# A change to a kernel

A Trainium2 kernel in raw Bass. Each change is traced through the code before it is run; then its result is given, and at the end why.

## The inputs

From the reference program:

~~~python
kernel_name = 'mk_adj_preln_d2_adj_r2_b048bf'
_drawn_inputs = setup_inputs
def setup_inputs(seed: int=0):
    np.random.seed(seed)
    _w = jnp.asarray
    def _rec_inputs():
        import jax
        import jax.numpy as jnp
        _gk = jax.random.key(seed)
        x = -0.0002928 + 1 * jax.random.normal(jax.random.fold_in(_gk, 1), (2048, 256), jnp.float32)
        _a = jax.random.bernoulli(jax.random.fold_in(_gk, 2), 0.000976562, (2048, 2048))
        _a = jnp.logical_or(_a, jnp.swapaxes(_a, -1, -2))
        _a = jnp.logical_or(_a, jnp.eye(2048, dtype=bool))
        _af = _a.astype(jnp.float32)
        _af = _af * jax.random.uniform(jax.random.fold_in(_gk, 3), (2048, 2048), jnp.float32, 0.05, 0.00012207)
        adj = _af
        return (x, adj)
    x, adj = _rec_inputs()
    def _L0_gnn_setup():
        import jax, jax.numpy as jnp
        import numpy as np
        N = 4096
        INPUT_DIM = 256
        HIDDEN_DIM = 128
        def gcn_layer(adj, x, w):
            return jax.nn.relu(adj @ (x @ w))
        key = jax.random.key(seed)
        ks = jax.random.split(key, 8)
        scale = 0.05
        X = jax.random.normal(ks[0], (N, INPUT_DIM), dtype=jnp.float32)
        adj_ = jax.random.uniform(ks[1], (N, N), dtype=jnp.float32) / N
        dims = [(INPUT_DIM, HIDDEN_DIM), (HIDDEN_DIM, HIDDEN_DIM), (HIDDEN_DIM, HIDDEN_DIM // 2), (HIDDEN_DIM // 2, HIDDEN_DIM), (HIDDEN_DIM, HIDDEN_DIM), (HIDDEN_DIM, INPUT_DIM)]
        Ws = [jax.random.normal(ks[2 + i], d, dtype=jnp.float32) * scale for i, d in enumerate(dims)]
        return {'X': X, 'adj_': adj_, 'W1': Ws[0], 'W2': Ws[1], 'W3': Ws[2], 'W4': Ws[3], 'W5': Ws[4], 'W6': Ws[5]}
    _L0_gnn_all = _L0_gnn_setup()
    _L0_gnn_in = {k: v for k, v in _L0_gnn_all.items() if k in ('W1', 'W2', 'W3', 'W4', 'W5', 'W6')}
    del _L0_gnn_all
    def _L1_gnn_setup():
        import jax, jax.numpy as jnp
        import numpy as np
        N = 4096
        IN_F = 256
        OUT_F = 256
        key = jax.random.key(seed)
        k1, k2, k3 = jax.random.split(key, 3)
        x = jax.random.normal(k1, (N, IN_F), dtype=jnp.float32)
        adj = jax.random.uniform(k2, (N, N), dtype=jnp.float32)
        W = jax.random.normal(k3, (IN_F, OUT_F), dtype=jnp.float32) * 0.1
        return {'x': x, 'adj': adj, 'W': W}
    _L1_gnn_all = _L1_gnn_setup()
    _L1_gnn_in = {k: v for k, v in _L1_gnn_all.items() if k in ('W',)}
    del _L1_gnn_all
    return {'x': x, 'adj': adj, 'L0_gnn_W1': _L0_gnn_in['W1'], 'L0_gnn_W2': _L0_gnn_in['W2'], 'L0_gnn_W3': _L0_gnn_in['W3'], 'L0_gnn_W4': _L0_gnn_in['W4'], 'L0_gnn_W5': _L0_gnn_in['W5'], 'L0_gnn_W6': _L0_gnn_in['W6'], 'L1_gnn_W': _L1_gnn_in['W']}
def setup_inputs(seed=0):
    import zlib
    import numpy as np
    out = dict(_drawn_inputs(seed))
    spreads = {}
    factors = {'L0_gnn_W1': 8.0,
     'L0_gnn_W2': 8.0,
     'L0_gnn_W3': 8.0,
     'L0_gnn_W4': 8.0,
     'L0_gnn_W5': 8.0,
     'L0_gnn_W6': 8.0}
    for name, (base, spread) in spreads.items():
        noise = np.random.default_rng([zlib.crc32(name.encode()), seed]).standard_normal(out[name].shape)
        drawn = base * np.exp(spread * noise) if base else spread * noise
        out[name] = jnp.asarray(drawn.astype(out[name].dtype))
    for name, factor in factors.items():
        out[name] = (out[name] * factor).astype(out[name].dtype)
    return out
~~~

## The kernel

This version passes the check below. Parts that the changes do not touch are left out, as marked.

~~~python
from contextlib import ExitStack
import concourse.bass as bass
from concourse import mybir
P = 128
F32 = mybir.dt.float32
F16 = mybir.dt.float16
BF16 = mybir.dt.bfloat16
I32 = mybir.dt.int32
ALU = mybir.AluOpType
ACT = mybir.ActivationFunctionType
AX = mybir.AxisListType
RMAX = bass.bass_isa.ReduceOp.max
EXPONENT = 0x7F800000
MIRROR = 0x7F000000
TINY = 1e-30
R_SLACK = 1.02
TO_HALF = 2.0 ** -14
EPS = 1e-5
W3_ROOM = 2.0 ** 10
T4_ROOM = 2.0 ** -6
W4_ROOM = 2.0 ** 5
W5_ROOM = 2.0 ** 13
ONE_BIT = 2.0 ** 23 + 1.0
def adjacency_net(nc, x, adj, adj_t, w1, w2, w3, w4, w5, w6, w7, out):
    N, D = x.shape
    NC = N // P
    H = w1.shape[1]
    Q = w3.shape[1]
    IT = 512
    G = N // IT
    CG = IT // P
    LN_BOUND = float(D) ** 0.5
# ... lines 33 to 35 left out
    with ExitStack() as ctx:
        def sb(name, shape, dt):
            return ctx.enter_context(nc.sbuf_tensor(name, shape, dt))
        def sem(name):
            return ctx.enter_context(nc.semaphore(name))
        at_hi = sb("at_hi", [P, NC, N], F16)
        at_lo = sb("at_lo", [P, NC, N], F16)
        ring = sb("ring", [P, CG, N], F32)
        xs = sb("xs", [P, NC, D], F32)
        z_hi = sb("z_hi", [P, 2, NC, P], F16)
        z_lo = sb("z_lo", [P, 2, NC, P], F16)
        wts = sb("wts", [P, 5 * P + Q], F32)
        w6s = sb("w6s", [P, D], F32)
        w7s = sb("w7s", [P, 2, D], F32)
        zT = sb("zT", [P, IT], F32)
        eye = sb("eye", [P, P], F32)
        eyeb = sb("eyeb", [P, P], BF16)
        onesb = sb("onesb", [P, P], BF16)
        tabrow = sb("tabrow", [P, N], BF16)
        eye2 = sb("eye2", [P, Q], F16)
        ones = sb("ones", [P, P], F32)
        stat = sb("stat", [P, CG, 6], F32)
        mv = sb("mv", [P, NC, 2], F32)
        var = sb("var", [P, NC], F32)
        half = sb("half", [P, NC], F32)
        rstd = sb("rstd", [P, NC], F32)
        nbias = sb("nbias", [P, NC], F32)
        rowsum = sb("rowsum", [P, NC], F32)
        colk = sb("colk", [P, NC], F32)
# ... lines 65 to 68 left out
        degree = sb("degree", [P, NC], F32)
        ainv = sb("ainv", [P, NC], F32)
        ascale = sb("ascale", [P, NC], F32)
        cnorm = sb("cnorm", [P, 8], F32)
        R = sb("R", [P, 1], F32)
        K = sb("K", [P, 8], F32)
# ... lines 75 to 104 left out
        spare = sb("spare", [P, CG], F32)
        W1 = wts[:, 0:2 * P].rearrange("p (h n) -> p h n", h=2)
        W2 = wts[:, 2 * P:3 * P]
        W3 = wts[:, 3 * P:3 * P + Q]
        W5 = wts[:, 3 * P + Q:4 * P + Q]
        W4 = wts[:, 4 * P + Q:5 * P + Q]
        def flat(t, i, dt):
            return t[:, i, :, :].rearrange("p c f -> p (c f)").bitcast(dt)
        h_c = [flat(t, 1, F32).rearrange("p (c f) -> p c f", c=CG) for t in (z_hi, z_lo)]
        z1_h = [flat(t, 0, F32).rearrange("p (c f) -> p c f", c=NC // 2) for t in (z_hi, z_lo)]
        abs_h = [flat(t, 1, BF16) for t in (z_hi, z_lo)]
        hT = at_hi[:, :, N - IT:N].bitcast(F32)
        diag = w7s[:, :, :].bitcast(BF16)
        absw = at_lo[:, NC - 1, 0:3 * P + Q].bitcast(BF16)
        slot3 = ring[:, 3, :].bitcast(F16)
        again = (ring[:, 0, :], ring[:, 2, :])
        w7_halves = slot3[:, 0:4 * D].rearrange("p (s h n) -> p s h n", s=2, h=2)
        w6_halves = slot3[:, 4 * D:6 * D].rearrange("p (s n) -> p s n", s=2)
        x6 = ring[:, 0, 0:CG * D].rearrange("p (c f) -> p c f", c=CG)
        pT = ring[:, 1, 0:IT]
        gsrc = (pT, zT[:, :])
        gT = slot3[:, 6 * D:6 * D + 4 * IT].rearrange("p (h s n) -> p h s n", h=2, s=2)
        tH = gT[:, 0]
        mH = gT[:, 1]
        w45_halves = slot3[:, 6 * D + 4 * IT:6 * D + 4 * IT + 4 * P].rearrange("p (w s n) -> p w s n", w=2, s=2)
# ... lines 130 to 134 left out
        def abs_of(c):
            if c in (NC - 4, NC - 3):
                return abs_h[c % 2]
            return at_lo[:, c + CG if c < NC - CG else 2 * NC - 3 - c, :].bitcast(BF16)
        def z1_of(c):
            return z1_h[c // (NC // 2)][:, c % (NC // 2), :]
        acc = ctx.enter_context(nc.psum_tensor("acc", [P, G * IT], F32))
        work = ctx.enter_context(nc.psum_tensor("work", [P, G, IT], F32))
        work01 = work[:, 0:2, :].rearrange("p b n -> p (b n)")
        work2 = work01.rearrange("p (c f) -> p c f", c=CG)
        last4 = [acc[:, 2 * IT:2 * IT + D], acc[:, 3 * IT:3 * IT + D], work[:, 2, 0:D], work[:, 3, 0:D]]
        pieces = ((0, 1), (1, 2), (2, 4), (4, 8), (8, 12), (12, 16))
        x_in = [sem(f"x_in{p}") for p in range(len(pieces) - 1)]
# ... lines 148 to 152 left out
        consts = sem("consts")
        eyes = sem("eyes")
        absw_done = sem("absw_done")
        norm_mm = sem("norm_mm")
# ... lines 157 to 159 left out
        ln_var = sem("ln_var")
        ln_pow = sem("ln_pow")
        ln_ready = sem("ln_ready")
        xm_done = sem("xm_done")
        hT_mm = sem("hT_mm")
        hT_done = sem("hT_done")
        z1_mm = sem("z1_mm")
        z1_ready = sem("z1_ready")
        l1_mm = sem("l1_mm")
        r_mm = sem("r_mm")
        red_done = sem("red_done")
        redm_done = sem("redm_done")
        diag_ready = sem("diag_ready")
        tab_mm = sem("tab_mm")
        tab_ready = sem("tab_ready")
        z_mm = sem("z_mm")
        z_act = sem("z_act")
        z_split = sem("z_split")
        abs_done = sem("abs_done")
        a_scale = sem("a_scale")
        a_hi = sem("a_hi")
        a_lo = sem("a_lo")
        acc_done = sem("acc_done")
        t_ready = sem("t_ready")
        z_scale = sem("z_scale")
        zmax_done = sem("zmax_done")
        gmax_done = sem("gmax_done")
# ... lines 187 to 210 left out
        W_LOADS = 5
        TAB_BANK = (0, 1, 0, 1)
        block = ctx.enter_context(nc.Block())
        @block.sync
        def _(sp):
            def load_x(p):
                a, b = (0, pieces[1][1]) if p == 0 else pieces[p + 1]
                sp.dma_start(xs[:, a:b, :], x_v[:, a:b, :]).then_inc(x_in[p], 16)
            def load_columns(c):
                sp.dma_start(ring[:, c % CG, :], adj_t[c * P:(c + 1) * P, :]).then_inc(row_in[c % CG], 16)
            load_x(0)
            sp.dma_start(W1, w1.rearrange("(h p) n -> p h n", p=P)).then_inc(w_first, 16)
            sp.dma_start(ring[:, 0, 0:N // 2], adj_t[0:P, 0:N // 2]).then_inc(left_in, 16)
            sp.dma_start(ring[:, 0, N // 2:N], adj_t[0:P, N // 2:N]).then_inc(row_in[0], 16)
            load_x(1)
            load_columns(1)
            load_x(2)
            load_columns(2)
            for dst, src in ((W2, w2), (W3, w3), (W5, w5), (W4[0:Q, :], w4), (W4[Q:P, :], w4)):
                sp.dma_start(dst, src).then_inc(w_in, 16)
            load_columns(3)
            load_x(3)
            load_x(4)
            sp.dma_start(w6s[:, :], w6).then_inc(w_late, 16)
            for c in range(CG, NC):
                sp.wait_ge(l1_mm, c - CG + 1)
                sp.wait_ge(a_lo, c - CG + 1)
                load_columns(c)
            sp.wait_ge(tab_mm, G)
            sp.dma_start(w7s[:, :, :], w7.rearrange("(h p) n -> p h n", p=P)).then_inc(w_late, 16)
            sp.wait_ge(acc_done, G)
            sp.wait_ge(a_lo, NC)
            for b in range(NC):
                if b >= 2:
                    sp.wait_ge(deg_row, b - 1)
                sp.dma_start(again[b % 2], adj[b * P:(b + 1) * P, :]).then_inc(again_in[b % 2], 16)
            stores = [CG * g for g in range(G)] + [NC - 2, NC - 1, NC]
            for c, d in zip(stores, stores[1:]):
                sp.wait_ge(o_done, d)
                sp.dma_start(out_v[:, c:d, :], xs[:, c:d, :]).then_inc(stored, 16)
            sp.wait_ge(stored, 16 * (len(stores) - 1))
        @block.gpsimd
        def _(pool):
            nc.gpsimd.memset(half[:, :], -0.5).then_inc(consts, 1)
            nc.gpsimd.memset(ones[:, :], 1.0).then_inc(consts, 1)
            nc.gpsimd.memset(eye[:, :], 0.0).then_inc(pool_step, 1)
            pool.wait_ge(pool_step, 1)
            nc.gpsimd.affine_select(out=eye[:, :], in_=eye[:, :], compare_op=ALU.not_equal, fill=1.0, base=0,
                                    pattern=[[-1, P]], channel_multiplier=1).then_inc(consts, 1)
            nc.gpsimd.memset(mirror[:, :], MIRROR).then_inc(consts, 1)
            pool.wait_ge(consts, 4)
            pool_steps = [1]
            def pool_then(ins):
                pool_steps[0] += 1
                ins.then_inc(pool_step, 1)
                pool.wait_ge(pool_step, pool_steps[0])
            def deviations(p):
                a, b = pieces[p]
                pool.wait_ge(ln_var, p + 1)
                nc.gpsimd.tensor_tensor(rstd[:, a:b], var[:, a:b], half[:, a:b], ALU.pow).then_inc(ln_pow, 1)
            def column_scale(c):
                c = slice(c, c + 1)
                pool.wait_ge(abs_done, c.stop)
                nc.gpsimd.tensor_scalar(colz[:, c], rowsum[:, c], TINY, TO_HALF, ALU.max, ALU.mult)
                pool_then(nc.gpsimd.tensor_scalar(colk[:, c], rowsum[:, c], TINY, TO_HALF * ONE_BIT, ALU.max, ALU.mult))
                pool_then(nc.gpsimd.tensor_tensor(colz[:, c], colk[:, c], colz[:, c], ALU.subtract))
                pool_then(nc.gpsimd.tensor_tensor(ainv[:, c], colk[:, c], colz[:, c], ALU.subtract))
                nc.gpsimd.tensor_tensor(ascale[:, c].bitcast(I32), mirror[:, :], ainv[:, c].bitcast(I32),
                                        ALU.subtract).then_inc(a_scale, 1)
            deviations(0)
            deviations(1)
# ... lines 282 to 307 left out
        def _(act):
            def hT_copy(p):
                a, b = pieces[p]
                act.wait_ge(hT_mm, p + 1)
                nc.scalar.activation(hT[:, a:b, :], work01[:, 0:(b - a) * D].rearrange("p (c f) -> p c f", c=b - a),
                                     ACT.Copy).then_inc(hT_done, 1)
            def column_sums(c):
                if c == 0:
                    act.wait_ge(left_in, 16)
                act.wait_ge(row_in[c % CG], 16 * (c // CG) + 16)
                if c >= NC - 2:
                    act.wait_ge(r_mm, 3)
                nc.scalar.activation(abs_of(c), ring[:, c % CG, :], ACT.Abs,
                                     accum_out=rowsum[:, c:c + 1]).then_inc(abs_done, 1)
            def high_halves(c):
                act.wait_ge(a_scale, c + 1)
                act.wait_ge(z1_mm, [k for k, (a, b) in enumerate(pieces) if a <= c < b][0] + 1)
                nc.scalar.activation(at_hi[:, c, :], ring[:, c % CG, :], ACT.Copy,
                                     scale=ascale[:, c:c + 1]).then_inc(a_hi, 1)
            def tab_copy(g):
                act.wait_ge(tab_mm, g + 1)
                nc.scalar.activation(tabrow[:, g * IT:(g + 1) * IT], work[:, TAB_BANK[g], :],
                                     ACT.Copy).then_inc(tab_ready, 1)
            hT_copy(0)
            hT_copy(1)
            column_sums(0)
            for c in range(NC - 1):
                column_sums(c + 1)
                if c == 0:
                    hT_copy(2)
                if c == 1:
                    hT_copy(3)
                high_halves(c)
                if c == 1:
                    act.wait_ge(w_in, 16 * W_LOADS)
                    nc.scalar.activation(absw, wts[:, 2 * P:5 * P + Q], ACT.Abs).then_inc(absw_done, 1)
                if c == 8:
                    tab_copy(0)
                    tab_copy(1)
                if c == NC - 3:
                    tab_copy(2)
            high_halves(NC - 1)
            tab_copy(3)
            def z_bank(l, it, width):
                b = work[:, 0, :] if l == 5 else acc[:, bass.ds(it * IT, CG * width)]
                return b.rearrange("p (c f) -> p c f", c=CG)
            def hi(l, it, width, relu=False):
                act.wait_ge(z_mm, it + (4 * l - 3))
                if relu:
                    act.wait_ge(z_split, it + 4 * (l - 1))
                    nc.scalar.activation(tmp[:, :, 0:Q], z_bank(l, it, Q), ACT.Relu).then_inc(z_act, 1)
                else:
                    nc.scalar.activation(z_hi[:, l % 2, bass.ds(it * CG, CG), 0:width],
                                         z_bank(l, it, width), ACT.Copy,
                                         scale=mm[:, l + 1:l + 2]).then_inc(z_act, 1)
            def row_degrees(b):
                act.wait_ge(again_in[b % 2], 16 * (b // 2) + 16)
                nc.scalar.activation(again[b % 2], again[b % 2], ACT.Copy,
                                     accum_out=degree[:, b:b + 1]).then_inc(deg_row, 1)
            def t_hi(l, it):
# ... lines 368 to 374 left out
                src, scale = {2: (zT[:, :], tmul2[:, 0:1]), 3: (zT[:, :], mm[:, 4:5]), 4: (pT, tmul4[:, 0:1])}[l]
                nc.scalar.activation(tH[:, 0, :], src, ACT.Copy, scale=scale).then_inc(t_high, 1)
            def mid_hi(it):
                act.wait_ge(mid_mm, it + 1)
                if it > 0:
                    act.wait_ge(z_mm, it + 4 * 3)
                nc.scalar.activation(mH[:, 0, :], work[:, it, :], ACT.Relu).then_inc(mid_high, 1)
            act.wait_ge(z_scale, 1)
            for it in range(G):
# ... lines 384 to 391 left out
            for it in range(G):
                t_hi(3, it)
                hi(3, it, P, relu=True)
                row_degrees(CG * 2 + it)
            act.wait_ge(z_scale, 4)
# ... lines 397 to 407 left out
            def g6_high(it):
                act.wait_ge(acc_done, 4 * 5 + it + 1)
                nc.scalar.activation(gT[:, 0, 0, :], acc[:, it * IT:(it + 1) * IT], ACT.Copy,
                                     scale=gmul[:, 0:1]).then_inc(g_hi, 1)
            def normed(dst, k, r, n):
                return nc.scalar.activation(dst, xs[:, k:k + 1, :], ACT.Relu, scale=r[:, k:k + 1], bias=n[:, k:k + 1])
# ... lines 414 to 423 left out
            def identity(it):
                if it > 0:
                    act.wait_ge(yt_mm, it)
                for c in range(CG):
                    last = normed(y32[:, c:c + 1, :], it * CG + c, rstd_i, nbias_i)
                last.then_inc(yI_done, 1)
            def identity_copy(it):
                act.wait_ge(yt_mm, it + 1)
                for h in range(2):
                    last = nc.scalar.activation(yI[:, h, :], work[:, h, :], ACT.Copy)
                last.then_inc(yI_copied, 1)
            def g_high(it, h):
                act.wait_ge(t_ready, 4 * 5 + 2 * it + h + 1)
                nc.scalar.activation(gT[:, h, 0, :], gsrc[h], ACT.Copy).then_inc(g_hi, 1)
            def result_relu(it):
                if it > 0:
                    act.wait_ge(o_done, it * CG)
                for c in range(CG):
                    act.wait_ge(gw_mm, it * CG + (c + 1))
                    nc.scalar.activation(tmp[:, c, :], last4[c], ACT.Relu,
                                         scale=dO[:, bass.ds(it * CG + c, 1)]).then_inc(o_relu, 1)
# ... lines 445 to 457 left out
        def _(dve):
            steps = [0]
            def step(ins):
                steps[0] += 1
                ins.then_inc(dve_step, 1)
                dve.wait_ge(dve_step, steps[0])
            def loop_step(ins, i, per, n):
                if per == 0:
                    step(ins)
                    return
                ins.then_inc(dve_step, 1)
                dve.wait_ge(dve_step, i * per + (steps[0] + n))
            def scale_of(l, bound, signal, count):
                step(nc.vector.tensor_scalar(bnd[:, l:l + 1], bound, TINY, TO_HALF, ALU.max, ALU.mult))
                step(nc.vector.tensor_scalar(zinv[:, l:l + 1].bitcast(I32), bnd[:, l:l + 1].bitcast(I32), EXPONENT,
                                             None, ALU.bitwise_and))
                nc.vector.reciprocal(zmul[:, l:l + 1], zinv[:, l:l + 1]).then_inc(signal, 1)
                dve.wait_ge(signal, count)
            dve.wait_ge(consts, 3)
            nc.vector.tensor_copy(eyeb[:, :], eye[:, :]).then_inc(eyes, 1)
            nc.vector.tensor_copy(onesb[:, :], ones[:, :]).then_inc(eyes, 1)
            nc.vector.tensor_tensor(eye2[:, :], eye[:, 0:Q], eye[:, Q:P], ALU.add).then_inc(eyes, 1)
            def ln_stats(p):
                a, b = pieces[p]
                dve.wait_ge(x_in[max(p - 1, 0)], 16)
                for c in range(a, b):
                    last = nc.vector.bn_stats(stat[:, c - a, :], xs[:, c, :])
                step(last)
                for c in range(a, b):
                    last = nc.vector.bn_aggr(mv[:, c, :], stat[:, c - a, :])
                step(last)
                nc.vector.tensor_scalar(var[:, a:b], mv[:, a:b, 1], EPS, None, ALU.add).then_inc(ln_var, 1)
            def centred(p):
                a, b = pieces[p]
                if p >= 4:
                    dve.wait_ge(hT_mm, p - 1)
                for c in range(a, b):
                    last = nc.vector.tensor_scalar(h_c[c // CG % 2][:, c % CG, :], xs[:, c, :], mv[:, c, 0:1], 0.0,
                                                   ALU.subtract, ALU.max)
                last.then_inc(xm_done, 1)
            def z1_scaled(p):
                a, b = pieces[p]
                dve.wait_ge(ln_pow, p + 1)
                dve.wait_ge(z1_mm, p + 1)
                for c in range(a, b):
                    last = nc.vector.tensor_scalar(z1_of(c), work[:, 3, (c - a) * P:(c - a + 1) * P], rstd[:, c:c + 1],
                                                   None, ALU.mult)
                last.then_inc(z1_ready, 1)
            def column_scale(c):
                c = slice(c, c + 1)
                dve.wait_ge(abs_done, c.stop)
                dve.wait_ge(a_scale, c.start)
                step(nc.vector.tensor_scalar(colz[:, c], rowsum[:, c], TINY, TO_HALF, ALU.max, ALU.mult))
                step(nc.vector.tensor_scalar(ainv[:, c].bitcast(I32), colz[:, c].bitcast(I32), EXPONENT, None,
                                             ALU.bitwise_and))
                nc.vector.reciprocal(ascale[:, c], ainv[:, c]).then_inc(a_scale, 1)
            def hT_taken(p):
                a, b = pieces[p]
                dve.wait_ge(hT_mm, p + 1)
                nc.vector.tensor_copy(hT[:, a:b, :], work01[:, 0:(b - a) * D].rearrange(
                    "p (c f) -> p c f", c=b - a)).then_inc(hT_done, 1)
            def low_halves(c):
                dve.wait_ge(a_hi, c + 1)
                if c >= CG:
                    dve.wait_ge(r_mm, c // CG if c < NC - 2 else 5)
                nc.vector.scalar_tensor_tensor(out=at_lo[:, c, :], in0=ring[:, c % CG, :], scalar=ascale[:, c:c + 1],
                                               in1=at_hi[:, c, :], op0=ALU.mult, op1=ALU.subtract).then_inc(a_lo, 1)
            def diagonals(g):
                dve.wait_ge(a_scale, (g + 1) * CG)
                if g >= 2:
                    dve.wait_ge(tab_mm, g - 1)
                nc.vector.tensor_tensor(diag[:, g % 2, :].rearrange("p (c n) -> p c n", c=CG),
                                        eyeb[:, :].unsqueeze(1).to_broadcast([P, CG, P]),
                                        ainv[:, g * CG:(g + 1) * CG].unsqueeze(2).to_broadcast([P, CG, P]),
                                        ALU.mult).then_inc(diag_ready, 1)
            def w1_maximum():
                dve.wait_ge(w_first, 16)
                nc.vector.tensor_reduce(red[:, 2:3], W1, AX.XY, ALU.max, apply_absolute_value=True)
            def z_maximum(l, width):
                step(nc.vector.tensor_reduce(colz[:, :], z_hi[:, (l - 1) % 2, :, 0:width], AX.X, ALU.max,
                                             apply_absolute_value=True))
                step(nc.vector.tensor_tensor(colz[:, :], colz[:, :], ascale[:, :], ALU.mult))
                nc.vector.tensor_reduce(zmax[:, l:l + 1], colz[:, :], AX.X, ALU.max).then_inc(zmax_done, 1)
            def evacuate(l, it, relu):
                if l == 1 and it > 0:
                    dve.wait_ge(z_mm, it)
                dve.wait_ge(acc_done, it + (4 * (l - 1) + 1))
                src, t, d = acc[:, bass.ds(it * IT, IT)], tabrow[:, bass.ds(it * IT, IT)], pT if l == 4 else zT[:, :]
                if relu:
                    ins = nc.vector.scalar_tensor_tensor(out=d, in0=src, scalar=0.0, in1=t, op0=ALU.max, op1=ALU.mult)
                else:
                    ins = nc.vector.tensor_tensor(d, src, t, ALU.mult)
                ins.then_inc(t_ready, 1)
            def lo(l, it, width):
                dve.wait_ge(z_act, it + (4 * l - 3))
                c = bass.ds(it * CG, CG)
                if width == P:
                    dst = z_lo[:, l % 2, c, :]
                else:
                    dst = z_hi[:, l % 2, c, Q:P]
                src = work[:, 0, :] if l == 5 else acc[:, bass.ds(it * IT, CG * width)]
                nc.vector.scalar_tensor_tensor(
                    out=dst, in0=src.rearrange("p (c f) -> p c f", c=CG),
                    scalar=mm[:, l + 1:l + 2], in1=z_hi[:, l % 2, c, 0:width], op0=ALU.mult,
                    op1=ALU.subtract).then_inc(z_split, 1)
            def scale_of_t4():
                step(nc.vector.tensor_scalar(tinv4[:, :], gmax[:, 4:5], K[:, 7:8], TINY * TO_HALF, ALU.mult, ALU.max))
                step(nc.vector.tensor_scalar(tinv4[:, :].bitcast(I32), tinv4[:, :].bitcast(I32), EXPONENT, None,
                                             ALU.bitwise_and))
                step(nc.vector.reciprocal(tmul4[:, :], tinv4[:, :]))
                step(nc.vector.tensor_scalar(tmul4[:, :], tmul4[:, :], T4_ROOM, None, ALU.mult))
                step(nc.vector.tensor_tensor(wboth[:, :], wboth[:, :], tinv4[:, :], ALU.mult))
            def scale_of_t2():
                step(nc.vector.tensor_scalar(tinv2[:, :], gmax[:, 2:3], K[:, 7:8], TINY * TO_HALF, ALU.mult, ALU.max))
                step(nc.vector.tensor_scalar(tinv2[:, :].bitcast(I32), tinv2[:, :].bitcast(I32), EXPONENT, None,
                                             ALU.bitwise_and))
                nc.vector.tensor_tensor(w3back[:, :], w3back[:, :], tinv2[:, :], ALU.mult)
                step(nc.vector.reciprocal(tmul2[:, :], tinv2[:, :]))
# ... lines 576 to 603 left out
            def own_maxima():
                nc.vector.tensor_reduce(red[:, 1:2], ainv[:, :], AX.X, ALU.max)
                dve.wait_ge(r_mm, 5)
                nc.vector.tensor_reduce(red[:, 0:1], work[:, 2, :], AX.X, ALU.max).then_inc(red_done, 1)
            def bounds():
                dve.wait_ge(redm_done, 1)
                step(nc.vector.tensor_scalar(R[:, :], redm[:, 0:1], R_SLACK, None, ALU.mult))
                step(nc.vector.tensor_scalar(K[:, 7:8], R[:, :], redm[:, 1:2], TO_HALF, ALU.mult, ALU.mult))
                step(nc.vector.tensor_scalar(K[:, 2:3], K[:, 7:8], cnorm[:, 2:3], redm[:, 2:3], ALU.mult, ALU.mult))
                step(nc.vector.tensor_scalar(bnd[:, 2:3], K[:, 2:3], float(D), TINY * TO_HALF, ALU.mult, ALU.max))
                take_scale(2)
            def more_bounds():
                nc.vector.tensor_scalar(K[:, 3:4], K[:, 7:8], cnorm[:, 3:4], None, ALU.mult)
                nc.vector.tensor_scalar(K[:, 4:5], K[:, 7:8], 1.0, None, ALU.mult)
                nc.vector.tensor_scalar(K[:, 6:7], K[:, 7:8], 1.0, None, ALU.mult)
                step(nc.vector.tensor_scalar(K[:, 5:6], K[:, 7:8], cnorm[:, 5:6], cnorm[:, 4:5], ALU.mult, ALU.mult))
            def weight_norms():
                dve.wait_ge(norm_mm, 1)
                for l, n, width in ((2, 0, P), (3, P, Q), (5, P + Q, P), (4, 2 * P + Q, P)):
                    last = nc.vector.tensor_reduce(cnorm[:, l:l + 1], work[:, 2, n:n + width], AX.X, ALU.max)
                last.then_inc(norm_read, 1)
            for p in range(2):
                ln_stats(p)
                centred(p)
            z1_scaled(0)
            ln_stats(2)
            centred(2)
            z1_scaled(1)
            ln_stats(3)
            centred(3)
            w1_maximum()
            z1_scaled(2)
            for c in range(NC - 2):
                if c == 5:
                    diagonals(0)
                    hT_taken(4)
                if c == 7:
                    diagonals(1)
                if c == 9:
                    hT_taken(5)
                if c == 11:
                    diagonals(2)
                if c == 2:
                    weight_norms()
                if c % 4 == 2 and c < 12:
                    z1_scaled(c // 4 + 3)
                low_halves(c)
                if c in (3, 7):
                    ln_stats(c // 4 + 4)
                    centred(c // 4 + 4)
                if c == NC - 4:
                    column_scale(NC - 2)
            dve.wait_ge(tab_ready, 1)
            evacuate(1, 0, True)
            column_scale(NC - 1)
            diagonals(3)
            own_maxima()
            dve.wait_ge(tab_ready, 2)
            evacuate(1, 1, True)
            bounds()
            low_halves(NC - 2)
            dve.wait_ge(tab_ready, 3)
            evacuate(1, 2, True)
            lo(1, 0, P)
            lo(1, 1, P)
            dve.wait_ge(tab_ready, 4)
            evacuate(1, 3, True)
            lo(1, 2, P)
            low_halves(NC - 1)
            lo(1, 3, P)
            more_bounds()
            dve.wait_ge(z_split, 4)
            def split(l, it):
                if l == 3:
                    dve.wait_ge(z_act, it + (4 * l - 3))
                    c = bass.ds(it * CG, CG)
                    step(nc.vector.tensor_copy(z_hi[:, 1, c, 0:Q], tmp[:, :, 0:Q]))
                    nc.vector.tensor_tensor(z_hi[:, 1, c, Q:P], tmp[:, :, 0:Q], z_hi[:, 1, c, 0:Q],
                                            ALU.subtract).then_inc(z_split, 1)
                else:
                    lo(l, it, Q if l == 2 else P)
            def t_lo(l, it):
                dve.wait_ge(t_high, 4 * (l - 2) + it + 1)
                src, scale = {2: (zT[:, :], tmul2[:, 0:1]), 3: (zT[:, :], mm[:, 4:5]), 4: (pT, tmul4[:, 0:1])}[l]
                nc.vector.scalar_tensor_tensor(out=tH[:, 1, :], in0=src, scalar=scale, in1=tH[:, 0, :], op0=ALU.mult,
                                               op1=ALU.subtract).then_inc(t_split, 1)
            def mid_lo(it):
                dve.wait_ge(mid_high, it + 1)
                nc.vector.scalar_tensor_tensor(out=mH[:, 1, :], in0=work[:, it, :], scalar=0.0, in1=mH[:, 0, :],
                                               op0=ALU.max, op1=ALU.subtract).then_inc(mid_split, 1)
            def halved(w, k, room, halves, signal):
                step(nc.vector.tensor_scalar(w, w, wrec[:, k:k + 1], room, ALU.mult, ALU.mult))
                step(nc.vector.tensor_copy(halves[:, 0], w))
                nc.vector.tensor_tensor(halves[:, 1], w, halves[:, 0], ALU.subtract).then_inc(signal, 1)
            def weight_powers():
                step(nc.vector.tensor_scalar(wpow[:, :], cnorm[:, 3:6], TINY, None, ALU.max))
                step(nc.vector.tensor_scalar(wpow[:, :].bitcast(I32), wpow[:, :].bitcast(I32), EXPONENT, None,
                                             ALU.bitwise_and))
                nc.vector.tensor_scalar(w3back[:, :], wpow[:, 0:1], 1.0 / W3_ROOM, None, ALU.mult)
                nc.vector.tensor_scalar(wboth[:, :], wpow[:, 1:2], wpow[:, 2:3], 1.0 / (T4_ROOM * W4_ROOM * W5_ROOM),
                                        ALU.mult, ALU.mult)
                step(nc.vector.reciprocal(wrec[:, :], wpow[:, :]))
            def late_maxima():
                dve.wait_ge(w_late, 32)
                nc.vector.tensor_reduce(wmax[:, 0:1], w6s[:, :], AX.X, ALU.max, apply_absolute_value=True)
                nc.vector.tensor_reduce(wmax[:, 1:2], w7s[:, :, :], AX.XY, ALU.max,
                                        apply_absolute_value=True).then_inc(wmax_done, 1)
            def degrees():
                dve.wait_ge(deg_row, NC)
                nc.vector.tensor_scalar(t16[:, :], degree[:, :], 1.0, None, ALU.add).then_inc(deg_sum, 1)
            def degree_scale():
                dve.wait_ge(deg_pow, 1)
                step(nc.vector.tensor_tensor(dY[:, :], dcol[:, :], ainv[:, :], ALU.mult))
                step(nc.vector.tensor_reduce(zmax[:, 6:7], dcol[:, :], AX.X, ALU.max))
                nc.vector.tensor_reduce(zmax[:, 7:8], dY[:, :], AX.X, ALU.max).then_inc(zmax_done, 1)
# ... lines 719 to 789 left out
            def g_low(h):
                nc.vector.tensor_tensor(gT[:, h, 1, :], gsrc[h], gT[:, h, 0, :], ALU.subtract).then_inc(g_split, 1)
            def layer_6(it):
                dve.wait_ge(g_hi, it + 1)
                nc.vector.scalar_tensor_tensor(out=gT[:, 0, 1, :], in0=acc[:, it * IT:(it + 1) * IT],
                                               scalar=gmul[:, 0:1], in1=gT[:, 0, 0, :], op0=ALU.mult,
                                               op1=ALU.subtract).then_inc(g_split, 1)
# ... lines 797 to 838 left out
            def result(it):
                for c in range(CG):
                    dve.wait_ge(o_relu, it * CG + (c + 1))
                    k = bass.ds(it * CG + c, 1)
                    nc.vector.tensor_tensor(xs[:, k, :], xs[:, k, :], tmp[:, c:c + 1, :], ALU.add).then_inc(o_done, 1)
# ... lines 844 to 853 left out
            result(G - 1)
        @block.tensor
        def _(pe):
            def keep_warm(n, bank):
                for _ in range(n):
                    nc.tensor.matmul(work[:, bank, 0:P], ones[:, :], ones[:, :], start=True, stop=True)
            def transposes(p):
                a, b = pieces[p]
                pe.wait_ge(xm_done, p + 1)
                if p > 0:
                    pe.wait_ge(hT_done, p)
                if p == 5:
                    pe.wait_ge(tab_ready, 2)
                for c in range(a, b):
                    for h in range(2):
                        n = (2 * (c - a) + h) * P
                        last = nc.tensor.transpose(work01[:, n:n + P], h_c[c // CG % 2][:, c % CG, h * P:(h + 1) * P],
                                                   eye[:, :])
                last.then_inc(hT_mm, 1)
            def first_z(p):
                a, b = pieces[p]
                pe.wait_ge(hT_done, p + 1)
                if p == 0:
                    pe.wait_ge(w_first, 16)
                else:
                    pe.wait_ge(z1_ready, p)
                for c in range(a, b):
                    for h in range(2):
                        last = nc.tensor.matmul(work[:, 3, (c - a) * P:(c - a + 1) * P],
                                                hT[:, c, h * P:(h + 1) * P], W1[:, h, :], start=h == 0, stop=h == 1)
                last.then_inc(z1_mm, 1)
            def first_product(c, it):
                return nc.tensor.matmul(acc[:, it * IT:(it + 1) * IT], z1_of(c),
                                        ring[:, c % CG, it * IT:(it + 1) * IT], start=c == 0, stop=c == NC - 1)
# ... lines 888 to 896 left out
                    if c == 0 and it == G // 2:
                        pe.wait_ge(row_in[0], 16)
                    last = first_product(c, it)
                last.then_inc(l1_mm, 1)
            def row_sums(cs):
                for c in cs:
                    pe.wait_ge(abs_done, c + 1)
                    for t in range(G):
                        last = nc.tensor.matmul(work[32 * t:32 * t + 32, 2, :], onesb[:, 0:32],
                                                abs_of(c)[:, t * IT:(t + 1) * IT], start=c == 0, stop=c == NC - 1)
                last.then_inc(r_mm, 1)
            def tab_rows(g):
                pe.wait_ge(diag_ready, g + 1)
                pe.wait_ge(hT_done, 5 if g < 2 else 6)
                if g == 3:
                    pe.wait_ge(tab_ready, 2)
                nc.tensor.matmul(work[:, TAB_BANK[g], :], onesb[:, :], diag[:, g % 2, :], start=True,
                                 stop=True).then_inc(tab_mm, 1)
            def weight_norm_products():
                pe.wait_ge(absw_done, 1)
                nc.tensor.matmul(work[:, 2, 0:2 * P + Q], onesb[:, :], absw[:, 0:2 * P + Q], start=True, stop=True)
                nc.tensor.matmul(work[:, 2, 2 * P + Q:3 * P + Q], onesb[0:Q, :], absw[0:Q, 2 * P + Q:3 * P + Q],
                                 start=True, stop=True).then_inc(norm_mm, 1)
            def products(l, out_, j, i, first=False, last=False, n=IT):
                if l == 7:
                    zh, zl = z_hi[:, 0, j, :], z_lo[:, 0, j, :]
                elif l == 8:
                    zh, zl = y1[:, 0, j, :], y1[:, 1, j, :]
                else:
                    zh, zl = z_hi[:, (l - 1) % 2, j, :], z_lo[:, (l - 1) % 2, j, :]
# ... lines 927 to 955 left out
            def bank(it):
                return acc[:, bass.ds(it * IT, IT)]
            def to_nodes(l, it, w, width):
                pe.wait_ge(t_ready, it + (4 * (l - 1) + 1))
                for c in range(CG):
                    last = nc.tensor.matmul(acc[:, bass.ds(it * IT + c * width, width)], zT[:, c * P:(c + 1) * P], w,
                                            start=True, stop=True)
                last.then_inc(z_mm, 1)
            def halves_product(out_, h, c, w, start=True, stop=True):
                hi, lo = gT[:, h, 0, c * P:(c + 1) * P], gT[:, h, 1, c * P:(c + 1) * P]
                nc.tensor.matmul(out_, lo, w[:, 0], start=start, stop=False)
                nc.tensor.matmul(out_, hi, w[:, 1], start=False, stop=False)
                return nc.tensor.matmul(out_, hi, w[:, 0], start=False, stop=stop)
            def small_a(l, it):
                if l == 1:
                    to_nodes(1, it, W2, H)
                elif l == 2:
                    pe.wait_ge(w3_split, 1)
                    pe.wait_ge(t_split, it + 1)
                    for c in range(CG):
                        out_ = acc[:, bass.ds(it * IT + c * Q, Q)]
                        t_high_, t_low_ = tH[:, 0, c * P:(c + 1) * P], tH[:, 1, c * P:(c + 1) * P]
                        nc.tensor.matmul(out_, t_low_, w3_halves[:, 0], start=True, stop=False)
                        nc.tensor.matmul(out_, t_high_, w3_halves[:, 1], start=False, stop=False)
                        last = nc.tensor.matmul(out_, t_high_, w3_halves[:, 0], start=False, stop=True)
                    last.then_inc(z_mm, 1)
                elif l == 3:
                    pe.wait_ge(t_split, it + 5)
                    for c in range(CG):
                        out_ = acc[:, it * IT + c * Q:it * IT + (c + 1) * Q]
                        nc.tensor.matmul(out_, tH[:, 1, c * P:(c + 1) * P], eye2[:, :], start=True, stop=False)
                        last = nc.tensor.matmul(out_, tH[:, 0, c * P:(c + 1) * P], eye2[:, :], start=False, stop=True)
                    last.then_inc(z_mm, 1)
                elif l == 4:
                    pe.wait_ge(t_split, it + 9)
                    pe.wait_ge(w45_split, 2)
                    w4 = w45_halves[:, 0]
                    nc.tensor.matmul(work[:, it, :], w4[:, 0], tH[:, 1, :], start=True, stop=False)
                    nc.tensor.matmul(work[:, it, :], w4[:, 1], tH[:, 0, :], start=False, stop=False)
                    nc.tensor.matmul(work[:, it, :], w4[:, 0], tH[:, 0, :], start=False, stop=True).then_inc(mid_mm, 1)
                elif l == 5:
                    pe.wait_ge(t_ready, it + (4 * 4 + 1))
                    pe.wait_ge(z_split, it + 4 * 4)
                    for c in range(CG):
                        last = nc.tensor.transpose(work[:, 0, c * P:(c + 1) * P], zT[:, c * P:(c + 1) * P], eye[:, :])
                    last.then_inc(z_mm, 1)
                elif l == 6:
                    pe.wait_ge(g_split, it + 1)
                    for c in range(CG):
                        last = halves_product(work2[:, c, :], 0, c, w6_halves)
                    last.then_inc(z_mm, 1)
            def small_b(it):
                pe.wait_ge(mid_split, it + 1)
                w5 = w45_halves[:, 1]
                for c in range(CG):
                    out_, n = acc[:, it * IT + c * P:it * IT + (c + 1) * P], slice(c * P, (c + 1) * P)
                    nc.tensor.matmul(out_, mH[:, 1, n], w5[:, 0], start=True, stop=False)
                    nc.tensor.matmul(out_, mH[:, 0, n], w5[:, 1], start=False, stop=False)
                    last = nc.tensor.matmul(out_, mH[:, 0, n], w5[:, 0], start=False, stop=True)
                last.then_inc(z_mm, 1)
            pe.wait_ge(consts, 3)
# ... lines 1017 to 1041 left out
            columns(8)
            tab_rows(0)
            tab_rows(1)
            columns(9)
            transposes(5)
# ... lines 1047 to 1049 left out
            row_sums(range(8, 12))
            tab_rows(2)
            def last_columns(its, cs):
                for c in cs:
                    pe.wait_ge(row_in[c % CG], 16 * (c // CG) + 16)
                for it in its:
                    for c in cs:
                        done = first_product(c, it)
                    if cs[-1] == NC - 1:
                        done.then_inc(acc_done, 1)
            pe.wait_ge(z1_ready, 6)
            last_columns((0, 1), (12, 13))
            row_sums((12, 13))
            last_columns((0, 1), (14,))
            last_columns((0, 1), (15,))
            last_columns((2,), (12, 13))
            row_sums((14, 15))
            small_a(1, 0)
            last_columns((2,), (14, 15))
            tab_rows(3)
            last_columns((3,), (12, 13))
            small_a(1, 1)
            last_columns((3,), (14, 15))
            small_a(1, 2)
            def slots(l, it, of):
                return {{2: 5 if l == 2 else 2, 6: 5 if l == 6 else 2}.get(of, 2): lambda: small_a(l, it)}
            unit(2, bank(0), 0, slots(1, G - 1, 2), z_count=1)
            with pe.Fori(1, G) as it:
                unit(2, bank(it), it * IT, slots(2, it - 1, 2))
            early, late = range(12), range(12, NC)
            pe.wait_ge(z_split, 6)
            narrow_unit(3, 1, js=range(2))
# ... lines 1082 to 1101 left out
            def y_transposed(it):
# ... lines 1103 to 1105 left out
                for h in range(2):
                    for c in range(CG):
                        last = nc.tensor.transpose(work[:, h, c * P:(c + 1) * P], y32[:, c, h * P:(h + 1) * P],
                                                   eye[:, :])
                last.then_inc(yt_mm, 1)
            def last_product(it, h):
                pe.wait_ge(g_split, it * 2 + (4 + 1 + h))
                for c in range(CG):
                    done = halves_product(last4[c], h, c, w7_halves[:, :, h], start=h == 0, stop=h == 1)
                    if h == 1:
                        done.then_inc(gw_mm, 1)
            def very_last_product():
                for c in range(CG):
                    if c % 2 == 0:
                        pe.wait_ge(t_ready, 4 * 5 + 2 * G + c // 2)
                    nc.tensor.matmul(last4[c], zT[:, c * P:(c + 1) * P], w7s[:, 1, :], start=False,
                                     stop=True).then_inc(gw_mm, 1)
            def last_small():
                pe.wait_ge(x_relu, G - 1)
                small_a(6, G - 1)
            def next_first_product(it):
                pe.wait_ge(o_relu, it * CG)
                last_product(it, 0)
# ... lines 1129 to 1144 left out
_INS = ["x", "adj", "adj_t", "L0_gnn_W1", "L0_gnn_W2", "L0_gnn_W3", "L0_gnn_W4", "L0_gnn_W5", "L0_gnn_W6", "L1_gnn_W"]
def kernel(**inputs):
# ... lines 1147 to 1152 left out
    for name in _INS:
        a = _np.ascontiguousarray(inputs["adj"].T if name == "adj_t" else inputs[name])
        arrays[f"in_{name}"] = a
        args.append(nc.dram_tensor(f"in_{name}", a.shape, _mybir.dt.from_np(a.dtype), kind="ExternalInput").ap())
    out = nc.dram_tensor("out", arrays["in_x"].shape, _mybir.dt.float32, kind="ExternalOutput").ap()
# ... lines 1158 to 1160 left out
~~~

## The check

Each version is built for the chip and then run in the instruction-level simulator with its race detector on. The run must end, and the outputs must be finite and agree with the reference within bounds. A version can fail by a data race, a semaphore race, a deadlock, NaN or inf, wrong values, a read of memory that it has not written, or a refusal by the build. The simulator fills memory that was never written with NaN and refuses most reads of bytes that still belong to an earlier tile.

## Change 1, to the kernel above

~~~diff
--- before.py
+++ after.py
@@ -49,7 +49,7 @@
         w7s = sb("w7s", [P, 2, D], F32)
         zT = sb("zT", [P, IT], F32)
         eye = sb("eye", [P, P], F32)
-        eyeb = sb("eyeb", [P, P], BF16)
+        tab_rows_dram = nc.dram_tensor("tab_rows", (NC, P), BF16, kind="Internal").ap()
         onesb = sb("onesb", [P, P], BF16)
         tabrow = sb("tabrow", [P, N], BF16)
         eye2 = sb("eye2", [P, Q], F16)
@@ -114,7 +114,7 @@
         z1_h = [flat(t, 0, F32).rearrange("p (c f) -> p c f", c=NC // 2) for t in (z_hi, z_lo)]
         abs_h = [flat(t, 1, BF16) for t in (z_hi, z_lo)]
         hT = at_hi[:, :, N - IT:N].bitcast(F32)
-        diag = w7s[:, :, :].bitcast(BF16)
+        tab_turned = w7s[0:CG, :, :].bitcast(BF16)
         absw = at_lo[:, NC - 1, 0:3 * P + Q].bitcast(BF16)
         slot3 = ring[:, 3, :].bitcast(F16)
         again = (ring[:, 0, :], ring[:, 2, :])
@@ -169,9 +169,10 @@
         r_mm = sem("r_mm")
         red_done = sem("red_done")
         redm_done = sem("redm_done")
-        diag_ready = sem("diag_ready")
         tab_mm = sem("tab_mm")
-        tab_ready = sem("tab_ready")
+        tab_cast = sem("tab_cast")
+        tab_out = [sem(f"tab_out{g}") for g in range(G)]
+        tab_in = [sem(f"tab_in{g}") for g in range(G)]
         z_mm = sem("z_mm")
         z_act = sem("z_act")
         z_split = sem("z_split")
@@ -232,11 +233,28 @@
             load_x(3)
             load_x(4)
             sp.dma_start(w6s[:, :], w6).then_inc(w_late, 16)
+            def tab_rows_out(g):
+                sp.wait_ge(tab_cast, g + 1)
+                sp.dma_start(tab_rows_dram[g * CG:(g + 1) * CG, :],
+                             tab_turned[:, g // 2, g % 2 * P:g % 2 * P + P]).then_inc(tab_out[g], 16)
+            def tab_rows_in(g):
+                sp.wait_ge(tab_out[g], 16)
+                sp.dma_start(tabrow[:, g * IT:(g + 1) * IT],
+                             tab_rows_dram[g * CG:(g + 1) * CG, :].rearrange("c p -> (c p)").unsqueeze(0).to_broadcast(
+                                 [P, IT])).then_inc(tab_in[g], 16)
             for c in range(CG, NC):
                 sp.wait_ge(l1_mm, c - CG + 1)
                 sp.wait_ge(a_lo, c - CG + 1)
                 load_columns(c)
-            sp.wait_ge(tab_mm, G)
+                if c == 12:
+                    tab_rows_out(0)
+                    tab_rows_out(1)
+                if c == 13:
+                    tab_rows_in(0)
+                    tab_rows_in(1)
+            for g in range(2, G):
+                tab_rows_out(g)
+                tab_rows_in(g)
             sp.dma_start(w7s[:, :, :], w7.rearrange("(h p) n -> p h n", p=P)).then_inc(w_late, 16)
             sp.wait_ge(acc_done, G)
             sp.wait_ge(a_lo, NC)
@@ -326,8 +344,8 @@
                                      scale=ascale[:, c:c + 1]).then_inc(a_hi, 1)
             def tab_copy(g):
                 act.wait_ge(tab_mm, g + 1)
-                nc.scalar.activation(tabrow[:, g * IT:(g + 1) * IT], work[:, TAB_BANK[g], :],
-                                     ACT.Copy).then_inc(tab_ready, 1)
+                nc.scalar.activation(tab_turned[:, g // 2, g % 2 * P:g % 2 * P + P], work[0:CG, TAB_BANK[g], 0:P],
+                                     ACT.Copy).then_inc(tab_cast, 1)
             hT_copy(0)
             hT_copy(1)
             column_sums(0)
@@ -347,7 +365,6 @@
                 if c == NC - 3:
                     tab_copy(2)
             high_halves(NC - 1)
-            tab_copy(3)
             def z_bank(l, it, width):
                 b = work[:, 0, :] if l == 5 else acc[:, bass.ds(it * IT, CG * width)]
                 return b.rearrange("p (c f) -> p c f", c=CG)
@@ -474,7 +491,6 @@
                 nc.vector.reciprocal(zmul[:, l:l + 1], zinv[:, l:l + 1]).then_inc(signal, 1)
                 dve.wait_ge(signal, count)
             dve.wait_ge(consts, 3)
-            nc.vector.tensor_copy(eyeb[:, :], eye[:, :]).then_inc(eyes, 1)
             nc.vector.tensor_copy(onesb[:, :], ones[:, :]).then_inc(eyes, 1)
             nc.vector.tensor_tensor(eye2[:, :], eye[:, 0:Q], eye[:, Q:P], ALU.add).then_inc(eyes, 1)
             def ln_stats(p):
@@ -522,14 +538,9 @@
                     dve.wait_ge(r_mm, c // CG if c < NC - 2 else 5)
                 nc.vector.scalar_tensor_tensor(out=at_lo[:, c, :], in0=ring[:, c % CG, :], scalar=ascale[:, c:c + 1],
                                                in1=at_hi[:, c, :], op0=ALU.mult, op1=ALU.subtract).then_inc(a_lo, 1)
-            def diagonals(g):
-                dve.wait_ge(a_scale, (g + 1) * CG)
-                if g >= 2:
-                    dve.wait_ge(tab_mm, g - 1)
-                nc.vector.tensor_tensor(diag[:, g % 2, :].rearrange("p (c n) -> p c n", c=CG),
-                                        eyeb[:, :].unsqueeze(1).to_broadcast([P, CG, P]),
-                                        ainv[:, g * CG:(g + 1) * CG].unsqueeze(2).to_broadcast([P, CG, P]),
-                                        ALU.mult).then_inc(diag_ready, 1)
+            def last_tab_copy():
+                dve.wait_ge(tab_mm, G)
+                nc.vector.tensor_copy(tab_turned[:, 1, P:2 * P], work[0:CG, TAB_BANK[3], 0:P]).then_inc(tab_cast, 1)
             def w1_maximum():
                 dve.wait_ge(w_first, 16)
                 nc.vector.tensor_reduce(red[:, 2:3], W1, AX.XY, ALU.max, apply_absolute_value=True)
@@ -635,14 +646,9 @@
             z1_scaled(2)
             for c in range(NC - 2):
                 if c == 5:
-                    diagonals(0)
                     hT_taken(4)
-                if c == 7:
-                    diagonals(1)
                 if c == 9:
                     hT_taken(5)
-                if c == 11:
-                    diagonals(2)
                 if c == 2:
                     weight_norms()
                 if c % 4 == 2 and c < 12:
@@ -653,20 +659,20 @@
                     centred(c // 4 + 4)
                 if c == NC - 4:
                     column_scale(NC - 2)
-            dve.wait_ge(tab_ready, 1)
+            dve.wait_ge(tab_in[0], 16)
             evacuate(1, 0, True)
             column_scale(NC - 1)
-            diagonals(3)
             own_maxima()
-            dve.wait_ge(tab_ready, 2)
+            last_tab_copy()
+            dve.wait_ge(tab_in[1], 16)
             evacuate(1, 1, True)
             bounds()
             low_halves(NC - 2)
-            dve.wait_ge(tab_ready, 3)
+            dve.wait_ge(tab_in[2], 16)
             evacuate(1, 2, True)
             lo(1, 0, P)
             lo(1, 1, P)
-            dve.wait_ge(tab_ready, 4)
+            dve.wait_ge(tab_in[3], 16)
             evacuate(1, 3, True)
             lo(1, 2, P)
             low_halves(NC - 1)
@@ -863,7 +869,7 @@
                 if p > 0:
                     pe.wait_ge(hT_done, p)
                 if p == 5:
-                    pe.wait_ge(tab_ready, 2)
+                    pe.wait_ge(tab_cast, 2)
                 for c in range(a, b):
                     for h in range(2):
                         n = (2 * (c - a) + h) * P
@@ -906,12 +912,12 @@
                                                 abs_of(c)[:, t * IT:(t + 1) * IT], start=c == 0, stop=c == NC - 1)
                 last.then_inc(r_mm, 1)
             def tab_rows(g):
-                pe.wait_ge(diag_ready, g + 1)
+                pe.wait_ge(a_scale, (g + 1) * CG)
                 pe.wait_ge(hT_done, 5 if g < 2 else 6)
-                if g == 3:
-                    pe.wait_ge(tab_ready, 2)
-                nc.tensor.matmul(work[:, TAB_BANK[g], :], onesb[:, :], diag[:, g % 2, :], start=True,
-                                 stop=True).then_inc(tab_mm, 1)
+                if g >= 2:
+                    pe.wait_ge(tab_cast, g - 1)
+                nc.tensor.transpose(work[0:CG, TAB_BANK[g], 0:P], ainv[:, g * CG:(g + 1) * CG],
+                                    eye[:, :]).then_inc(tab_mm, 1)
             def weight_norm_products():
                 pe.wait_ge(absw_done, 1)
                 nc.tensor.matmul(work[:, 2, 0:2 * P + Q], onesb[:, :], absw[:, 0:2 * P + Q], start=True, stop=True)
@@ -1065,8 +1071,8 @@
             last_columns((2,), (12, 13))
             row_sums((14, 15))
             small_a(1, 0)
+            tab_rows(3)
             last_columns((2,), (14, 15))
-            tab_rows(3)
             last_columns((3,), (12, 13))
             small_a(1, 1)
             last_columns((3,), (14, 15))
~~~

### Trace

1. Hunks, in order.
   - `eyeb` (SBUF) goes. `tab_rows_dram`, (16, 128) BF16 in DRAM, comes.
   - `diag` becomes `tab_turned = w7s[0:CG]` as BF16, shape [4, 2, 512].
   - `diag_ready` and `tab_ready` go. `tab_cast`, `tab_out[0..3]` and `tab_in[0..3]` come.
   - SP: `tab_rows_out` and `tab_rows_in` at c == 12, c == 13 and after the loop. The wait on `tab_mm` before the `w7s` load goes.
   - ACT: `tab_copy` writes `tab_turned`, and `tab_copy(3)` goes.
   - DVE: the `eyeb` copy and its `eyes` increment go, as do the `diagonals` calls. `last_tab_copy` comes. `evacuate` waits move to `tab_in`.
   - PE: `transposes(5)` waits on `tab_cast`. `tab_rows` becomes a transpose of `ainv`. `tab_rows(3)` moves before `last_columns((2,), (14, 15))`.

2. Values. The old matmul gave `out[p, c*128+n] = ainv[n, 4g+c]` on every partition. The new transpose puts `ainv[n, 4g+c]` at `work[c, bank, n]`, with shapes [128, 4] to [4, 128]. By the Trainium skill a transpose computes `in.T @ identity`, here with float32 `eye`, and needs no 128-column input. The copy lands at `tab_turned[c, g//2, g%2*128 + n]`: g = 0 at [0, 0:128], g = 1 at [0, 128:256], g = 3 at [1, 128:256]. The DRAM rows 4g to 4g+3 read flat give index c*128+n, broadcast to 128 partitions, the same layout. The BF16 cast applies to the powers of two that `ainv` holds, as `diag` did. Values agree.

3. Legality. `work` and `ainv` are float32, PE writes PSUM, and ACT and DVE read PSUM at partition 0 into SBUF. The DMAs are BF16 to BF16 on SP, touch no PSUM, and repeat only a source, which the Trainium skill allows. The identity has 128 partitions, matching the contraction.

4. Is `ainv` written before PE reads it? On Pool, `ainv` goes through `pool_then` before the `ascale` instruction that increments `a_scale`; on DVE it goes through `step` before the reciprocal. So `a_scale >= 4, 8, 12, 16` covers columns 0..3 up to 12..15. Counts 15 and 16 come from DVE, which first waits for 14 and 15, so no increment is out of turn. The new read is closed by that wait.

5. Can `tab_cast >= 3` be met by the wrong increment? ACT gives three and DVE one. DVE's `last_tab_copy` waits `tab_mm >= 4`, and `tab_rows(3)` waits only `tab_cast >= 2`, so that pair alone does not order it after `tab_copy(2)`. However, `tab_rows(3)` follows `row_sums((14, 15))` on PE, which waits `abs_done >= 16`. ACT issues `column_sums(15)` at its c = 14, after `tab_copy(2)` at c = 13. The Trainium skill calls the ACT queue strict FIFO, and PE matmuls complete in program order. `column_scale(15)` on DVE waits on the same sixteenth increment. The DVE increment is therefore always the fourth.

6. PSUM banks 0 and 1. `tab_rows(0)` and `(1)` wait `hT_done >= 5`, so `hT_taken(4)` has read. `transposes(5)` fills both banks (8 × 128 columns) after `tab_cast >= 2`, so both ACT reads are over. `tab_rows(2)` into bank 0 waits `hT_done >= 6`. `tab_rows(3)` into bank 1 does too, and may run beside ACT's read of bank 0: different banks. DVE reads bank 1 after `tab_mm >= 4`, while the following PE work goes to `acc`. Later uses of bank 1 come behind `t_ready`, which DVE raises after that copy. No conflict appears.

7. `w7s` reuse. Formerly `tab_mm >= G` guarded the load. Now `tab_rows_in(g)` waits `tab_out[g] >= 16` for each g, 0 and 1 inside the loop, 2 and 3 after it. By the Trainium skill a full 16 means the data has landed, so each read of `tab_turned` is over before `w7` overwrites it, and `tab_cast` covers the writes.

8. DRAM round trip. The write of rows 4g..4g+3 raises `tab_out[g]`, and the read waits for it on the same queue. That wait is needed, because the Trainium skill says two DMAs on one queue are not ordered. Every group has its own semaphore, so partial counts cannot mix. `evacuate(1, g)` follows `tab_in[g] >= 16`. Later layers' uses of `tabrow` on DVE follow in program order.

9. Deadlock, early. SP at c = 12 has waited `l1_mm >= 9` and `a_lo >= 9`, then needs `tab_cast >= 2`. PE runs `tab_rows(0)` and `(1)` directly after `columns(8)`, needing `hT_done >= 5`, which DVE gives at its c = 5. ACT copies at its c = 8, needing chunk 9, already loaded. At c = 13 SP waits only on DMAs. Column 13's load precedes the `tab_rows_in` waits, and these need only the DMAs already issued at c = 12, so nothing needed later is withheld for good.

10. Deadlock, end. After c = 15, SP needs `tab_cast >= 3`; ACT reaches `tab_copy(2)` after column 14 with `tab_mm >= 3`. PE: `small_a(1, 0)` needs `evacuate(1, 0)`, which needs `tab_in[0]` and `acc_done >= 1`, both earlier. `tab_rows(3)` then needs `a_scale >= 16`, which DVE gives right after `evacuate(1, 0)`. `own_maxima` needs `r_mm >= 5`, issued before `small_a(1, 0)`. `last_tab_copy` needs `tab_mm >= 4`, with nothing in front of it on PE that waits for a later DVE step. SP then gets 4, and `tab_in[3]` frees `evacuate(1, 3)`. The cycle question closes.

11. Waits lost with removed blocks. `diag_ready` held PE behind DVE. In its place `a_scale >= 16` and `hT_done >= 5/6` stand at near the same DVE points, `z1_ready` is waited separately, and `diag` no longer exists. `diagonals` held DVE on `a_scale`; `own_maxima` reads `ainv` after `column_scale(15)` waited `a_scale >= 15` and stepped its own column. ACT's lost `tab_mm >= 4` wait is followed by `z_scale` and `z_mm` waits in `hi`, so its `z_hi` writes still come after the row sums that read the aliased `abs_h`.

12. `eyes` now reaches 2, not 3. `onesb` and `eye2` still increment it. No printed line waits on it; a wait for 3 in the unseen PE opening would hang, while a wait for 2 now covers both tiles. The deciding line is left out. `columns`, `unit` and `a_plus_i` are partly left out, and no printed line still names `eyeb`, `diag`, `diag_ready` or `tab_ready`.

13. Weighing. No printed line yields a fault. The riskiest new access is SP's read of group 2 behind `tab_cast >= 3`, closed by `abs_done >= 16` in `row_sums((14, 15))` ahead of `tab_rows(3)`. The remaining doubt is the unseen wait on `eyes`. The forecast is a pass.

Verdict before the run: it passes the check (chance of passing: 77 in 100).

### Result

The version passed the check. It also gave the right result on a Trainium2 chip.

## Why change 1 passed

A near version failed with a semaphore race:

~~~text
SemaphoreRace: SP (I-104) waits for semaphore $134 tab_out >= 16, which can be met by SP (I-97) (incremented it to 16) and also by SP (I-99) (incremented it to 32): on hardware the wait may pass after either.
~~~

From that version to this one:

~~~diff
--- before.py
+++ after.py
@@ -172,5 +172,5 @@
         tab_mm = sem("tab_mm")
         tab_cast = sem("tab_cast")
-        tab_out = sem("tab_out")
+        tab_out = [sem(f"tab_out{g}") for g in range(G)]
         tab_in = [sem(f"tab_in{g}") for g in range(G)]
         z_mm = sem("z_mm")
@@ -237,7 +237,7 @@
                 sp.wait_ge(tab_cast, g + 1)
                 sp.dma_start(tab_rows_dram[g * CG:(g + 1) * CG, :],
-                             tab_turned[:, g // 2, g % 2 * P:g % 2 * P + P]).then_inc(tab_out, 16)
+                             tab_turned[:, g // 2, g % 2 * P:g % 2 * P + P]).then_inc(tab_out[g], 16)
             def tab_rows_in(g):
-                sp.wait_ge(tab_out, 16 * (g + 1))
+                sp.wait_ge(tab_out[g], 16)
                 sp.dma_start(tabrow[:, g * IT:(g + 1) * IT],
                              tab_rows_dram[g * CG:(g + 1) * CG, :].rearrange("c p -> (c p)").unsqueeze(0).to_broadcast(
~~~

The easiest place to break is the DRAM round trip. At c == 12 SP starts `tab_rows_out(0)` and `tab_rows_out(1)` with no wait for either transfer between them, so two writes to `tab_rows_dram` can be in flight when `tab_rows_in(0)` waits at c == 13. `tab_out = [sem(f"tab_out{g}") for g in range(G)]` with `sp.wait_ge(tab_out[g], 16)` ties each wait to one write.

The near version had one `tab_out` and waited for `16 * (g + 1)`. Its message names the pair: the wait I-104 for 16 could be met by I-97, which brings the count to 16, or by I-99, which brings it to 32. They are likely the writes of groups 0 and 1.

The deciding rule comes from the Trainium skill's DMA page and agrees with the message: up to 16 engines each post an increment independently, so two DMAs in flight on one semaphore can fill the count before the first has landed. Group 0 could then be read stale; that version on a chip: not run.

The same waits keep the later `w7` load from overwriting `tab_turned` while a transfer reads it. The third `tab_cast` comes from ACT, because `row_sums((14, 15))` waits for the sixteenth `abs_done` before `tab_rows(3)`, and ACT issues `tab_copy(2)` ahead of that increment.

The trace in hindsight. Step 8 decided it: "Every group has its own semaphore, so partial counts cannot mix" is exactly the point on which the near version failed. Steps 5 and 7 carry the other two risks, the third `tab_cast` and the `w7s` reload.

Step 6 is false in "may run beside ACT's read of bank 0": `tab_rows(3)` follows the PE wait `abs_done >= 16`, and `tab_copy(2)` precedes `column_sums(15)` on ACT's FIFO, so that read is over. Its conclusion of no conflict stands.

Step 9 is inexact in "At c = 13 SP waits only on DMAs": that pass of the loop first waits for `l1_mm` and `a_lo` to reach 10, and the waits added there are on `tab_out`, since SP never waits on `tab_in`. Neither count needs column 13, so its conclusion of no deadlock stands.

Step 12 rested on left-out lines; the pass settles that no unseen wait needs a third `eyes` increment.

To carry over. When a change stages data through DRAM with several DMAs in flight, check that every increment a wait does not count is ordered after that wait or after the increments it counts, since a shared counter with rising thresholds does not by itself identify which one landed.
